# A change to a kernel

A Trainium2 kernel in raw Bass. Each change is traced through the code before it is run; then its result is given, and at the end why.

## The inputs

The reference program's inputs, by name, type and shape:

~~~text
x: float32 [2, 1024, 2048]
ctx_4096: float32 [2, 2048, 2048]
L0_xattn_x1_scale: float32 [1]
L0_xattn_x1_zp: float32 [1]
L0_xattn_x2_scale: float32 [1]
L0_xattn_x2_zp: float32 [1]
L0_ffn_weight: float32 [2048, 2048]
L0_ffn_bias: float32 [2048]
L0_ffn_centroids: float32 [64, 2048]
L0_ffn_assignments: int32 [2048]
~~~

## The kernel

This version passes the check below. Parts that the changes do not touch are left out, as marked.

~~~python
from contextlib import ExitStack
import concourse.bass as bass
from concourse import mybir
ALU = mybir.AluOpType
ACT = mybir.ActivationFunctionType
AX = mybir.AxisListType
F32 = mybir.dt.float32
F16 = mybir.dt.float16
BF16 = mybir.dt.bfloat16
U8 = mybir.dt.uint8
I32 = mybir.dt.int32
P = 128
EPS = 1e-5
# ... lines 14 to 19 left out
def bass_xattn_ffn(nc, x, xT, ctx_t, params, w_t, cent_t, bias_t, assign_b, out_t):
    M, D = x.shape
    B, NT, HALVES, _, KH, _ = ctx_t.shape
    NK = HALVES * KH
    MB = M // B
    C = cent_t.shape[2]
    G = 512
    MT = MB // P
    OT = w_t.shape[0]
    GB, GA = MB // G, M // G
    T_ALL = B * NT
    assert B == 2 and NK * P == D and NT * P == D and OT == NT and MT == 8 and GB == 2
    y_dram = nc.dram_tensor("y_spill", (NT, P, M), F32, kind="Internal").ap()
    with ExitStack() as ctx:
        def sb(name, shape, dt):
            return ctx.enter_context(nc.sbuf_tensor(name, shape, dt))
        def sem(name):
            return ctx.enter_context(nc.semaphore(name))
        XY = sb("XY", [P, NT, M], F32)
        XYh = XY[:, :, :].rearrange("p n m -> p (n m)").bitcast(F16).rearrange("p (n m) -> p n m", n=NT)
        R0 = sb("R0", [P, 2 * NK * MB], U8)
# ... lines 41 to 46 stand in the diff
        acc0 = sb("acc0", [P, MB], F32)
        ident = sb("ident", [P, P], F16)
        onesN = sb("onesN", [P, P], F32)
        ones16 = sb("ones16", [P, P], F16)
        par = sb("par", [P, 4], F32)
        cst = sb("cst", [P, 16], F32)
        flag = sb("flag", [P, 1], I32)
        dparts = sb("dparts", [P, 2, 3], BF16)
# ... lines 55 to 61 stand in the diff
        rsel = sb("rsel", [P, 2, OT], F32)
# ... lines 63 to 69 stand in the diff
        def xs(t):
            return XY[:, bass.ds(2 * (t % XR), 2), MB:2 * MB]
        def xs_part(t, c):
            return XY[:, 2 * (t % XR) + c // 2, MB + (c % 2) * G:MB + (c % 2) * G + G]
        def q1T(b, k):
            if b == 1:
                return q1T1[:, k, :]
            n, h = NT // 2 + k // 2, k % 2
            return XYh[:, n, 2 * MB + h * MB:2 * MB + (h + 1) * MB]
        lnv = RX[:, :].bitcast(F32).rearrange("p (s m) -> p s m", s=4)
        MR, TT, acc1 = lnv[:, 0, :], [lnv[:, 1, :], lnv[:, 2, :]], lnv[:, 3, :]
        accs = [acc0[:, :], acc1]
        w_f = [RC[:, :, :].rearrange("p s n -> p (s n)").bitcast(F32), R0[:, 0:4 * D].bitcast(F32)]
        w_hi = [R0[:, 4 * D + 4 * D * s:4 * D + 4 * D * s + 2 * D].bitcast(F16).rearrange("p (k o) -> p k o", k=NK)
                for s in range(2)]
        w_lo = [R0[:, 6 * D + 4 * D * s:6 * D + 4 * D * s + 2 * D].bitcast(F16).rearrange("p (k o) -> p k o", k=NK)
                for s in range(2)]
        r0_rest = 12 * D
# ... lines 88 to 93 left out
        asg_i = xq[0:C, 0:2 * G].bitcast(I32)
        asg_f, asg_n = acc0[0:C, 0:G], acc0[0:C, G:2 * G]
        t_out = [acc0[:, 0:G], acc0[:, G:2 * G]]
        diag = xq[:, :].rearrange("p (t m) -> p t m", m=P)
        sst = sb("sst", [P, 3, MT], F32)
        qsel = sb("qsel", [P, B * MT], F32)
        hmax = sb("hmax", [P, B, C], F16)
        hall = sb("hall", [P, C], F16)
        csel = sb("csel", [C, 1], F16)
        cidx = sb("cidx", [C, 1], F32)
        cidx_i = sb("cidx_i", [C, 1], I32)
        ps = [ctx.enter_context(nc.psum_tensor(f"ps{i}", [P, G], F32)) for i in range(8)]
        ps_t = [ps[4 + h][:, :].bitcast(F16).rearrange("p (k m) -> p k m", m=P) for h in range(2)]
        (x_in0, x_in1, c_in0, c_in1, par_in, xt_in0, xt_in1, misc_in, asg_in, cent_in, w_in0, w_in1, y_in0, y_in1,
         spilled0, spilled1, stored0, stored1) = [sem(n) for n in (
            "x_in0 x_in1 c_in0 c_in1 par_in xt_in0 xt_in1 misc_in asg_in cent_in w_in0 w_in1 y_in0 y_in1 "
            "spilled0 spilled1 stored0 stored1").split()]
# ... lines 111 to 120 stand in the diff
            "hi_ready lo_ready").split()]
        wmax_ready, wall_ready, wscale_step, wscale_ready, whi_ready, wlo_ready = [
            sem(n) for n in "wmax_ready wall_ready wscale_step wscale_ready whi_ready wlo_ready".split()]
        cmax_ready, call_ready, cscale_step, chi_ready, clo_ready = [
            sem(n) for n in "cmax_ready call_ready cscale_step chi_ready clo_ready".split()]
        (logit_ready, soft_step, shift_ready, exp_ready, hits_ready, count_ready, csel_ready, rows_ready, rsel_ready,
         diag_ready, qb_ready, qbc_ready, onehot_step) = [sem(n) for n in (
            "logit_ready soft_step shift_ready exp_ready hits_ready count_ready csel_ready rows_ready rsel_ready "
            "diag_ready qb_ready qbc_ready onehot_step").split()]
        waited = sem("waited")
        dense_ready, masked_ready, final_step, osc_ready = [
            sem(n) for n in "dense_ready masked_ready final_step osc_ready".split()]
        banks = [[0, 1, 4, 5], [2, 3, 6, 7]]
        def place(o, g):
# ... lines 135 to 140 stand in the diff
                eng.wait_ge(s, value)
        def apart(eng, value):
            if not isinstance(value, int):
                eng.sem_inc(waited)
        def col(n):
            return cst[:, n:n + 1]
        block = ctx.enter_context(nc.Block())
        @block.sync
        def _(sp):
            def load_x(t, s):
                wait(sp, u8_ready, t - XR + 1)
                apart(sp, t)
                wait(sp, x_in[s], 8 * (t - s))
                apart(sp, t)
# ... lines 155 to 192 stand in the diff
                load_ctx(NT + n + 1)
                load_xT(1, n + 1, 1 - p)
            with sp.Fori(0, NT // 2 - 1) as i:
# ... lines 196 to 202 stand in the diff
            sp.dma_start(w_f[1], w_t[1]).then_inc(w_in[1], 16)
            def load_w(o, s):
                wait(sp, wlo_ready, o - 1)
                sp.dma_start(w_f[s], w_t[o]).then_inc(w_in[s], 16)
            def load_y(o, s):
                sp.dma_start(yt[:, s, :], y_dram[o]).then_inc(y_in[s], 16)
            def store(o, s):
                wait(sp, final_step, 2 * GA * (o + 1))
                sp.dma_start(out_t[o], yt[:, s, :]).then_inc(stored[s], 16)
            wait(sp, lo_ready, T_ALL)
            for s in range(2):
                wait(sp, spilled[s], 16 * T_ALL // 2)
# ... lines 215 to 218 left out
            for s in range(2):
                store(s, s)
                wait(sp, stored[s], 16)
                load_y(2 + s, s)
            with sp.Fori(1, OT // 2 - 1) as j:
                for s in range(2):
# ... lines 225 to 227 left out
                    wait(sp, stored[s], 16 * (j + 1))
                    load_y(o + 2, s)
            store(OT - 2, 0)
            for g in range(GA):
                wait(sp, final_step, 2 * (GA * (OT - 1) + g + 1))
                sp.dma_start(out_t[OT - 1, :, g * G:(g + 1) * G], yt[:, 1, g * G:(g + 1) * G]).then_inc(stored[1], 16)
            wait(sp, stored[0], 16 * (OT // 2))
            wait(sp, stored[1], 16 * (OT // 2 - 1 + GA))
        @block.gpsimd
        def _(pool):
            pool.memset(ident[:, :], 0.0).then_inc(consts, 1)
            pool.wait_ge(consts, 1)
            pool.affine_select(out=ident[:, :], in_=ident[:, :], compare_op=ALU.not_equal, fill=1.0,
                               base=0, pattern=[[-1, P]], channel_multiplier=1).then_inc(consts, 1)
            pool.memset(onesN[:, :], 1.0 / D).then_inc(consts, 1)
            pool.memset(ones16[:, :], 1.0).then_inc(consts, 1)
            pool.iota(cidx_i[:, :], pattern=[[0, 1]], base=0, channel_multiplier=1).then_inc(consts, 1)
            pool.wait_ge(consts, 5)
            pool.tensor_copy(cidx[:, :], cidx_i[:, :]).then_inc(consts, 1)
            def over_partitions(o, s):
                wait(pool, wmax_ready, o + 1)
# ... lines 249 to 262 stand in the diff
                for s in range(2):
                    spill_y(1, 2 * i + s, s)
            over_partitions(0, 0)
            pool.wait_ge(cmax_ready, 1)
            pool.partition_all_reduce(wst[:, 2, 1:2], wst[:, 2, 0:1], P, bass.bass_isa.ReduceOp.max).then_inc(call_ready, 1)
            over_partitions(1, 1)
            pool.wait_ge(consts, 6)
            pool.wait_ge(attn_ready, T_ALL * GB)
            pool.wait_ge(varp_ready, GB)
            for h in range(D // G):
                part = slice(h * G, (h + 1) * G)
# ... lines 274 to 277 left out
                pool.tensor_scalar(asg_n, asg_f, 0.0, float(C), ALU.is_lt, ALU.mult).then_inc(onehot_step, 1)
                pool.wait_ge(onehot_step, 5 * h + 2)
                pool.tensor_tensor(asg_f, asg_f, asg_n, ALU.add).then_inc(onehot_step, 1)
                pool.wait_ge(onehot_step, 5 * h + 3)
                pool.tensor_scalar(asg_f, asg_f, 0.0, float(C - 1), ALU.max, ALU.min).then_inc(onehot_step, 1)
                pool.wait_ge(onehot_step, 5 * h + 4)
                pool.tensor_scalar(onehot[:, part], asg_f, cidx[:, 0:1], None, ALU.is_equal).then_inc(onehot_step, 1)
                pool.wait_ge(onehot_step, 5 * h + 5)
            with pool.Fori(1, OT // 2) as j:
                for s in range(2):
# ... lines 288 to 301 stand in the diff
                    apart(act, m)
                    if b == 0:
                        dst = XYh[:, NT // 2 + 4 * h:NT // 2 + 4 * h + 4, 2 * MB:4 * MB].rearrange(
                            "p n (h m) -> p n h m", h=2)[:, :, :, bass.ts(m, P)]
                        src = ps_t[h].rearrange("p (n h) m -> p n h m", h=2)
# ... lines 307 to 323 stand in the diff
                apart(act, j)
                act.activation(TT[s], XY[:, j, b * MB:(b + 1) * MB], ACT.Square).then_inc(sq_ready, 1)
            def high(b, j, s):
                wait(act, xn_ready, b * NT + j + 1)
                apart(act, j)
                act.activation(XYh[:, j, 2 * b * MB:(2 * b + 1) * MB], TT[s], ACT.Copy).then_inc(hi_ready, 1)
            def mean_rows(b):
                for g in range(GB):
                    wait(act, mean_ready, GB * b + g + 1)
                    act.activation(MR[:, g * G:(g + 1) * G], ps[4 + g][:, :], ACT.Copy).then_inc(mu_ready, 1)
# ... lines 334 to 364 stand in the diff
            step0(MT - 2, 0)
            step0(MT - 1, 1, last=True)
            place_q1T(1, 2 * MT - 1, MT - 1)
            mean_rows(0)
# ... lines 369 to 375 stand in the diff
            with act.Fori(1, NT // 4) as i:
                square0(i)
            std_rows(0)
# ... lines 379 to 389 stand in the diff
                wait(act, wscale_ready, o + 1)
                if isinstance(o, int) and o < 2:
                    act.wait_ge(attn_ready, T_ALL * GB)
                elif isinstance(o, int) and o < 4:
                    act.wait_ge(dense_ready, place(o - 2, GA - 1))
                else:
                    act.wait_ge(dense_ready, GA * (o - 1))
                act.activation(w_hi[s].rearrange("p k o -> p (k o)"), w_f[s], ACT.Identity,
                               scale=wst[:, s, 4:5]).then_inc(whi_ready, 1)
# ... lines 399 to 401 left out
            act.activation(c_hi, c_f, ACT.Identity, scale=wst[:, 2, 4:5]).then_inc(chi_ready, 1)
# ... lines 403 to 405 left out
            with act.Fori(3, NT // 2) as i:
# ... lines 407 to 412 left out
            for b in range(B):
                act.wait_ge(shift_ready, b + 1)
                act.activation(soft, soft, ACT.Exp, scale=wst[:, 2, 6:7]).then_inc(exp_ready, 1)
            for r in range(GA):
                act.wait_ge(qb_ready, r + 1)
                act.activation(q_bc[:, r * G:(r + 1) * G], ps[7 - r % 2][:, :], ACT.Copy).then_inc(qbc_ready, 1)
            def mask_rows(o, s):
                wait(act, osc_ready, o + 1)
                for g in range(GA):
# ... lines 422 to 424 left out
                    act.activation(t_out[g % 2], ps[banks[s][g]][:, :], ACT.Identity, scale=osc[:, s, :],
                                   bias=bcol(o)).then_inc(masked_ready, 1)
# ... lines 427 to 439 left out
        def _(dve):
# ... lines 441 to 445 left out
            dve.wait_ge(par_in, 16)
            for a, (s, z, inv, nzi, d) in enumerate(((0, 1, INV_S1, NZI1, D1), (2, 3, INV_S2, NZI2, D2))):
                link(dve.reciprocal(col(inv), par[:, s:s + 1]))
                link(dve.tensor_scalar(col(nzi), par[:, z:z + 1], ZMAX, -ZMAX, ALU.min, ALU.max))
                link(dve.tensor_scalar(col(nzi), col(nzi), ROUND, None, ALU.add))
                link(dve.tensor_scalar(col(nzi), col(nzi), ROUND, -1.0, ALU.subtract, ALU.mult))
                link(dve.scalar_tensor_tensor(out=col(d), in0=col(nzi), scalar=-1.0, in1=par[:, z:z + 1],
                                              op0=ALU.mult, op1=ALU.subtract))
                link(dve.tensor_copy(dres[:, a:a + 1], col(d)))
                for part in range(3):
                    link(dve.tensor_copy(dparts[:, a, part:part + 1], dres[:, a:a + 1]))
                    link(dve.tensor_tensor(dres[:, a:a + 1], dres[:, a:a + 1], dparts[:, a, part:part + 1], ALU.subtract))
            link(dve.tensor_tensor(col(S12), par[:, 0:1], par[:, 2:3], ALU.mult))
            link(dve.tensor_scalar(col(SCRATCH), col(D1), 0.0, None, ALU.not_equal))
            link(dve.tensor_scalar(col(SCRATCH + 1), col(D2), 0.0, None, ALU.not_equal))
            dve.tensor_tensor(flag[:, :], col(SCRATCH), col(SCRATCH + 1), ALU.add).then_inc(const_ready, 1)
            def stats(t, s):
                dve.wait_ge(x_in[s], 8 * (t - s) + 16)
                apart(dve, t)
                for c in range(4):
                    last = dve.bn_stats(bnst[:, s, c, :], xs_part(t, c))
                last.then_inc(stat_step, 1)
# ... lines 468 to 506 stand in the diff
                else:
                    dve.wait_ge(acc_ready, b * NT + n)
                    dve.tensor_tensor(accs[b], accs[b], yv, ALU.add).then_inc(acc_ready, 1)
            def centre(b, j, s):
                dve.wait_ge(spilled[s], 8 * (b * NT + j - s) + 16)
                v = XY[:, j, b * MB:(b + 1) * MB]
                dve.tensor_tensor(v, v, MR, ALU.subtract).then_inc(xc_ready, 1)
            def add_square(b, j, s):
                dve.wait_ge(sq_ready, b * NT + j + 1)
                if isinstance(j, int) and j == 0:
                    dve.tensor_copy(accs[b], TT[s]).then_inc(accv_ready, 1)
                else:
                    dve.wait_ge(accv_ready, b * NT + j)
                    dve.tensor_tensor(accs[b], accs[b], TT[s], ALU.add).then_inc(accv_ready, 1)
            def inverse_std(b):
                base = 4 * b
                for g in range(GB):
                    dve.wait_ge(varp_ready, GB * b + g + 1)
                    last = dve.tensor_scalar(MR[:, g * G:(g + 1) * G], ps[4 + g][:, :], EPS, None, ALU.add)
                last.then_inc(vt_ready, 1)
                dve.wait_ge(vroot_ready, b + 1)
                dve.reciprocal(TT[0], TT[0]).then_inc(r_step, 1)
                dve.wait_ge(r_step, base + 1)
                dve.tensor_tensor(TT[1], TT[0], TT[0], ALU.mult).then_inc(r_step, 1)
                dve.wait_ge(r_step, base + 2)
                dve.scalar_tensor_tensor(out=MR, in0=TT[1], scalar=-0.5, in1=MR, op0=ALU.mult, op1=ALU.mult).then_inc(r_step, 1)
                dve.wait_ge(r_step, base + 3)
                dve.scalar_tensor_tensor(out=MR, in0=MR, scalar=1.5, in1=TT[0], op0=ALU.add, op1=ALU.mult).then_inc(r_step, 1)
                dve.wait_ge(r_step, base + 4)
            def scale_rows(b, j, s):
                wait(dve, hi_ready, b * NT + j - 1)
                wait(dve, lo_ready, b * NT + j - 1)
                dve.scalar_tensor_tensor(out=TT[s], in0=XY[:, j, b * MB:(b + 1) * MB], scalar=XN_SCALE, in1=MR,
                                         op0=ALU.mult, op1=ALU.mult).then_inc(xn_ready, 1)
            def low(b, j, s):
# ... lines 542 to 577 stand in the diff
                    n = 2 * i + p
                    for s in range(2):
                        part(2 * j + p, s)
                    add_attention(1, n, p)
                    add_sum(1, n)
            def centre_part(jj, s):
                j = 2 * jj + s
                centre(0, j, s)
                if isinstance(j, int) and j == 0:
                    return
                add_square(0, j - 1, 1 - s)
            def scale_part(jj, s):
                j = 2 * jj + s
                scale_rows(0, j, s)
                if isinstance(j, int) and j == 0:
# ... lines 593 to 603 left out
            def scale_chain(slot, from_sem, count, step, base):
# ... lines 605 to 608 left out
                dve.tensor_scalar(wbits[:, slot, :], big.bitcast(I32), 0x7F800000, None, ALU.bitwise_and).then_inc(step, 1)
                dve.wait_ge(step, base + 2)
                e = wbits[:, slot, :].bitcast(F32)
                dve.reciprocal(inv_e, e).then_inc(step, 1)
# ... lines 613 to 615 left out
            def scale_w(o, s):
                inv_e, sc = scale_chain(s, wall_ready, o + 1, wscale_step, 3 * o)
                dve.tensor_scalar(sc, inv_e, SPLIT_TOP, None, ALU.mult).then_inc(wscale_ready, 1)
# ... lines 619 to 643 left out
            dve.tensor_scalar(sc, inv_e, SPLIT_TOP, None, ALU.mult).then_inc(cscale_step, 1)
            dve.wait_ge(cscale_step, 4)
            dve.tensor_scalar(wst[:, 2, 6:7], wst[:, 2, 5:6], 1.0 / TEMPERATURE, None, ALU.mult).then_inc(clo_ready, 1)
            low_w(0, 0)
            dve.wait_ge(chi_ready, 1)
            dve.scalar_tensor_tensor(out=c_lo, in0=c_f, scalar=sc, in1=c_hi, op0=ALU.mult, op1=ALU.subtract).then_inc(clo_ready, 1)
            dve.wait_ge(mu_ready, 2 * GB)
# ... lines 651 to 672 left out
            for b in range(B):
# ... lines 674 to 676 left out
                dve.tensor_tensor(sv, lg, wide(mx), ALU.subtract).then_inc(shift_ready, 1)
# ... lines 678 to 685 left out
            dve.wait_ge(onehot_step, 5 * (D // G))
            for t in range(B * MT):
                last = dve.tensor_scalar(diag[:, t, :], ident[:, :], qsel[:, t:t + 1], None, ALU.mult)
            last.then_inc(diag_ready, 1)
            dve.wait_ge(count_ready, 1)
            dve.tensor_scalar(csel[:, :], ps[6][0:C, 0:1], 0.0, None, ALU.is_gt).then_inc(csel_ready, 1)
            dve.wait_ge(misc_in, 16)
            dve.wait_ge(rows_ready, 1)
            dve.tensor_copy(rsel[:, 0, :], ps[6][:, 64:64 + OT]).then_inc(rsel_ready, 1)
            dve.wait_ge(rsel_ready, 1)
            dve.tensor_tensor(rsel[:, 1, :], rsel[:, 0, :], bias_sb[:, :], ALU.mult).then_inc(rsel_ready, 1)
            dve.wait_ge(rsel_ready, 2)
            dve.wait_ge(qbc_ready, GA)
            def out_scale(o, s):
# ... lines 700 to 702 left out
                dve.tensor_tensor(osc[:, s, :], wst[:, s, 5:6], r, ALU.mult).then_inc(osc_ready, 1)
            def finish(o, s):
                dve.wait_ge(y_in[s], 16 * (o // 2 + 1))
                for g in range(GA):
                    n = GA * o + g
                    dve.wait_ge(masked_ready, n + 1)
                    dve.tensor_tensor(t_out[g % 2], t_out[g % 2], q_bc[:, g * G:(g + 1) * G], ALU.mult).then_inc(final_step, 1)
                    dve.wait_ge(final_step, 2 * n + 1)
                    yv = yt[:, s, g * G:(g + 1) * G]
                    dve.tensor_tensor(yv, yv, t_out[g % 2], ALU.add).then_inc(final_step, 1)
# ... lines 713 to 721 left out
                finish_and_next(s, s)
            with dve.Fori(1, OT // 2 - 1) as j:
                for s in range(2):
                    finish_and_next(2 * j + s, s)
            for s in range(2):
# ... lines 727 to 785 stand in the diff
                with pe.If(fraction != 0):
                    part(True)
# ... lines 788 to 796 stand in the diff
                for t in range(MT):
                    acc = ps[6 + b][:, t * C:(t + 1) * C]
                    for k in range(NK):
                        hi = XYh[:, k, 2 * b * MB + t * P:2 * b * MB + (t + 1) * P]
                        lo = XYh[:, k, (2 * b + 1) * MB + t * P:(2 * b + 1) * MB + (t + 1) * P]
                        ch, cl = c_hi[:, k * C:(k + 1) * C], c_lo[:, k * C:(k + 1) * C]
                        pe.matmul(acc, hi, ch, start=(k == 0), stop=False)
                        pe.matmul(acc, hi, cl, start=False, stop=False)
                        last = pe.matmul(acc, lo, ch, start=False, stop=(k == NK - 1))
                last.then_inc(logit_ready, 1)
            def dense(s, g, follow=False):
                b, mg = g // GB, g % GB
                acc = ps[banks[s][g]][:, :]
                for k in range(NK):
                    if follow:
                        pe.wait_ge(lo_ready, NT + k + 1)
                    hi = XYh[:, k, 2 * b * MB + mg * G:2 * b * MB + (mg + 1) * G]
# ... lines 814 to 816 left out
                    last = pe.matmul(acc, w_lo[s][:, k, :], hi, start=False, stop=(k == NK - 1))
                last.then_inc(dense_ready, 1)
# ... lines 819 to 830 left out
            pe.matmul(ps[6][0:C, 0:1], hall[:, :], ones16[:, 0:1], start=True, stop=True).then_inc(count_ready, 1)
            pe.wait_ge(csel_ready, 1)
            pe.wait_ge(onehot_step, 5 * (D // G))
            for o in range(OT):
                last = pe.matmul(ps[6][:, 64 + o:65 + o], onehot[:, o * P:(o + 1) * P], csel[:, :], start=True, stop=True)
            last.then_inc(rows_ready, 1)
            pe.wait_ge(diag_ready, 1)
            pe.wait_ge(rsel_ready, 1)
            for r in range(GA):
                wait(pe, qbc_ready, r - 1)
                for c in range(G // P):
                    last = pe.matmul(ps[7 - r % 2][:, c * P:(c + 1) * P], ones16[:, :], diag[:, r * (G // P) + c, :],
                                     start=True, stop=True)
                last.then_inc(qb_ready, 1)
# ... lines 845 to 854 left out
def kernel(x, ctx_4096, L0_xattn_x1_scale, L0_xattn_x1_zp, L0_xattn_x2_scale, L0_xattn_x2_zp,
# ... lines 856 to 859 left out
    b, rows, d = x.shape
# ... lines 861 to 882 left out
~~~

## The check

Each version is built for the chip and then run in the instruction-level simulator with its race detector on. The run must end, and the outputs must be finite and agree with the reference within bounds. A version can fail by a data race, a semaphore race, a deadlock, NaN or inf, wrong values, a read of memory that it has not written, or a refusal by the build. The simulator fills memory that was never written with NaN and refuses most reads of bytes that still belong to an earlier tile. The race detector takes semaphore waits and drains, with what follows from them, as order. Queue order serves between TensorE's matmuls and transposes, except in the row-tile case below; on another engine it does not order a compute instruction's write after an earlier compute instruction's read, whatever the distance. It also counts as data races, when nothing orders them, two engines on one PSUM bank and 32-partition quadrant, reads included; two matmuls from different row tiles of one tiling mode into one bank and quadrant; and two Pool instructions in which different Q7 cores both read or both write the same 16 partitions, the cores being counted from each operand's start partition. A wait on an engine's compute instruction covers its earlier compute instructions. Most reads of SBUF or PSUM bytes last written under another tensor's name are refused, padding included.

## Change 1, to the kernel above

~~~diff
--- before.py
+++ after.py
@@ -41,6 +41,8 @@
         RX = sb("RX", [P, 2 * D * 4], U8)
         xu8 = sb("xu8", [P, D], U8)
         xq = sb("xq", [P, D], F16)
+        xu = [xu8[:, :], RX[:, 0:D]]
+        xqs = [xq[:, :], RX[:, 2 * D:4 * D].bitcast(F16)]
         RC = sb("RC", [P, 2, KH * P * 4], U8)
         cu8 = sb("cu8", [P, 2, KH * P], U8)
         RQ = sb("RQ", [P, 2 * NK * P * 2], U8)
@@ -55,7 +57,7 @@
         dres = sb("dres", [P, 2], F32)
         bnst = sb("bnst", [P, 2, 4, 6], F32)
         mv = sb("mv", [P, 2, 2], F32)
-        vst = sb("vst", [P, 2, 6], F32)
+        vst = sb("vst", [P, 4, 2], F32)
         bias_sb = sb("bias_sb", [P, OT], F32)
         wst = sb("wst", [P, 3, 8], F32)
         wbits = sb("wbits", [P, 3, 1], I32)
@@ -63,7 +65,9 @@
         osc = sb("osc", [P, 2, 1], F32)
         ctx_f = [RC[:, h, :].bitcast(F32).rearrange("p (k n) -> p k n", k=KH) for h in range(2)]
         cu = [cu8[:, h, :].rearrange("p (k n) -> p k n", k=KH) for h in range(2)]
-        q2 = RQ[:, :].bitcast(F16).rearrange("p (s k n) -> p s k n", s=2, k=NK)
+        q2_a = RQ[:, :].bitcast(F16).rearrange("p (s k n) -> p s k n", s=2, k=NK)
+        q2_b = RX[:, 2 * D * 2:].bitcast(F16).rearrange("p (s k n) -> p s k n", s=2, k=NK)
+        q2 = [q2_a[:, 0], q2_a[:, 1], q2_b[:, 0], q2_b[:, 1]]
         q1T1 = R0[:, :].bitcast(F16).rearrange("p (k m) -> p k m", k=NK)
         yt = RX[:, :].bitcast(F32).rearrange("p (s d) -> p s d", s=2)
         XR = 4
@@ -111,10 +115,11 @@
         x_in, c_in, w_in, y_in, stored = [x_in0, x_in1], [c_in0, c_in1], [w_in0, w_in1], [y_in0, y_in1], [stored0, stored1]
         xt_in, spilled = [xt_in0, xt_in1], [spilled0, spilled1]
         consts, const_step, const_ready = [sem(n) for n in "consts const_step const_ready".split()]
-        stat_step, var_ready, root_ready, rstd_step, norm_ready, u8_ready, xq_ready, tp_ready, q1_ready = [
-            sem(n) for n in "stat_step var_ready root_ready rstd_step norm_ready u8_ready xq_ready tp_ready q1_ready".split()]
-        cu8_ready, q2_ready, attn_ready, y_ready, acc_ready = [
-            sem(n) for n in "cu8_ready q2_ready attn_ready y_ready acc_ready".split()]
+        stat_step, var_ready, root_ready, rstd_step, inv_ready, norm_ready, u8_ready, xq_ready, tp_ready, q1_ready = [
+            sem(n) for n in "stat_step var_ready root_ready rstd_step inv_ready norm_ready u8_ready xq_ready tp_ready q1_ready".split()]
+        cu8_ready0, cu8_ready1, q2_ready, attn_ready, y_ready, acc_ready = [
+            sem(n) for n in "cu8_ready0 cu8_ready1 q2_ready attn_ready y_ready acc_ready".split()]
+        cu8_ready = [cu8_ready0, cu8_ready1]
         (mean_ready, mu_ready, xc_ready, sq_ready, accv_ready, varp_ready, vt_ready, vroot_ready, r_step, xn_ready, hi_ready,
          lo_ready) = [sem(n) for n in (
             "mean_ready mu_ready xc_ready sq_ready accv_ready varp_ready vt_ready vroot_ready r_step xn_ready "
@@ -135,6 +140,12 @@
             if isinstance(o, int) and o < 2:
                 return 1 + 2 * o + g if g < GB else 3 + 2 * o + g
             return GA * o + g + 1
+        PEEL = 4
+        assert MT == 2 * PEEL
+        def group_no(b, n, g):
+            if b == 0 and isinstance(n, int) and n < PEEL:
+                return PEEL * g + n + 1
+            return GB * (b * NT + n) + g + 1
         INV_S1, INV_S2, S12, NZI1, NZI2, D1, D2, SCRATCH = range(8)
         def wait(eng, s, value):
             if not (isinstance(value, int) and value <= 0):
@@ -155,38 +166,37 @@
                 sp.dma_start(xs(t), x[bass.ts(t, P), :].rearrange("p (h m) -> p h m", h=2)).then_inc(x_in[s], 16)
             def load_ctx(T):
                 for h in range(2):
-                    wait(sp, cu8_ready, 2 * T - 1 + h)
+                    wait(sp, cu8_ready[h], T)
                     sp.dma_start(ctx_f[h], ctx_all[T, h]).then_inc(c_in[h], 16)
             ctx_all = ctx_t.rearrange("b n h p k m -> (b n) h p k m")
             xT_v = xT.rearrange("(n p) m -> n p m", p=P)
             def load_xT(b, n, s):
                 sp.dma_start(XY[:, n, b * MB:(b + 1) * MB], xT_v[n, :, b * MB:(b + 1) * MB]).then_inc(xt_in[s], 16)
             sp.dma_start(par[:, :], params).then_inc(par_in, 16)
-            load_x(0, 0)
-            load_x(1, 1)
-            load_ctx(0)
-            load_xT(0, 0, 0)
-            with sp.Fori(1, XR // 2) as j:
-                for s in range(2):
-                    load_x(2 * j + s, s)
-            with sp.Fori(XR // 2, MT // 2) as j:
-                for s in range(2):
-                    load_x(2 * j + s, s)
+            for j in range(PEEL):
+                load_x(2 * j, 0)
+                load_x(2 * j + 1, 1)
+                load_ctx(j)
+            for n in range(PEEL):
+                load_xT(0, n, n % 2)
             load_x(MT, 0)
+            load_x(MT + 1, 1)
             sp.dma_start(bias_sb[:, :], bias_t).then_inc(misc_in, 16)
-            def feed0(i, s, last=False):
-                for p in range(2):
-                    n = 2 * i + p
-                    load_ctx(n + 1)
-                    if p == 0 and not last:
-                        load_x(MT + i + 1, 1 - s)
-                    if not (last and p == 1):
-                        load_xT(0, n + 1, 1 - p)
-            with sp.Fori(0, MT // 2 - 1) as j:
+            def feed0(i, s, rows=True, last=False):
+                for p in range(1 if last else 2):
+                    load_ctx(2 * i + 2 + p)
+                if rows:
+                    load_x(MT + i + 2, s)
+                if not last:
+                    for p in range(2):
+                        load_xT(0, 2 * i + 2 + p, p)
+            load_x(MT + 2, 0)
+            feed0(1, 1)
+            with sp.Fori(1, MT // 2 - 1) as j:
                 for s in range(2):
                     feed0(2 * j + s, s)
-            feed0(MT - 2, 0)
-            feed0(MT - 1, 1, last=True)
+            feed0(MT - 2, 0, rows=False)
+            feed0(MT - 1, 1, rows=False, last=True)
             wait(sp, attn_ready, NT * GB)
             load_xT(1, 0, 0)
             def feed1(n, p):
@@ -196,7 +206,8 @@
                 for p in range(2):
                     feed1(2 * i + p, p)
             feed1(NT - 2, 0)
-            wait(sp, cu8_ready, 2 * T_ALL)
+            for h in range(2):
+                wait(sp, cu8_ready[h], T_ALL)
             sp.dma_start(w_f[0], w_t[0]).then_inc(w_in[0], 16)
             wait(sp, attn_ready, T_ALL * GB)
             sp.dma_start(c_f, cent_t.rearrange("p k c -> p (k c)")).then_inc(cent_in, 16)
@@ -249,14 +260,14 @@
                 apart(pool, o)
                 pool.partition_all_reduce(wst[:, s, 1:2], wst[:, s, 0:1], P, bass.bass_isa.ReduceOp.max).then_inc(wall_ready, 1)
             def spill_y(b, n, s):
-                wait(pool, y_ready, (b * NT + n + 1) * GB)
+                wait(pool, y_ready, group_no(b, n, GB - 1))
                 apart(pool, n)
                 wait(pool, spilled[s], 8 * (b * NT + n - s))
                 apart(pool, n)
                 pool.dma_start(y_dram[n, :, b * MB:(b + 1) * MB], XY[:, n, b * MB:(b + 1) * MB]).then_inc(spilled[s], 16)
-            for s in range(2):
-                spill_y(0, s, s)
-            with pool.Fori(1, NT // 2) as i:
+            for n in range(PEEL):
+                spill_y(0, n, n % 2)
+            with pool.Fori(PEEL // 2, NT // 2) as i:
                 for s in range(2):
                     spill_y(0, 2 * i + s, s)
             with pool.Fori(0, NT // 2) as i:
@@ -288,14 +299,14 @@
                     over_partitions(2 * j + s, s)
         @block.scalar
         def _(act):
-            def root(t, s):
-                wait(act, var_ready, t + 1)
-                act.activation(vst[:, s, 1:2], vst[:, s, 0:1], ACT.Sqrt).then_inc(root_ready, 1)
+            def root(t, s, tiles=1):
+                wait(act, var_ready, t + tiles)
+                act.activation(vst[:, 1, s:s + tiles], vst[:, 0, s:s + tiles], ACT.Sqrt).then_inc(root_ready, tiles)
             def to_u8(t, s):
                 wait(act, norm_ready, t + 1)
-                wait(act, xq_ready, t)
+                wait(act, xq_ready, t - 1)
                 apart(act, t)
-                act.activation(xu8[:, :].rearrange("p (h m) -> p h m", h=2), xs(t), ACT.Identity, bias=par[:, 1:2]).then_inc(u8_ready, 1)
+                act.activation(xu[s].rearrange("p (h m) -> p h m", h=2), xs(t), ACT.Identity, bias=par[:, 1:2]).then_inc(u8_ready, 1)
             def place_q1T(b, t, m):
                 for h in range(2):
                     wait(act, tp_ready, 2 * t + h + 1)
@@ -307,17 +318,17 @@
                     else:
                         dst, src = q1T1[:, 8 * h:8 * h + 8, bass.ts(m, P)], ps_t[h]
                     act.activation(dst, src, ACT.Copy).then_inc(q1_ready, 1)
-            def dequant_ctx(T, p):
+            def dequant_ctx(T, slot, free):
                 for h in range(2):
-                    wait(act, cu8_ready, 2 * T + h + 1)
+                    wait(act, cu8_ready[h], T + 1)
                     if h == 0:
-                        wait(act, attn_ready, (T - 1) * GB)
-                    act.activation(q2[:, p, KH * h:KH * (h + 1), :], cu[h], ACT.Identity, bias=col(NZI2)).then_inc(q2_ready, 1)
-            def quant_ctx(T):
-                for h in range(2):
+                        wait(act, attn_ready, free)
+                    act.activation(q2[slot][:, KH * h:KH * (h + 1), :], cu[h], ACT.Identity, bias=col(NZI2)).then_inc(q2_ready, 1)
+            def quant_ctx(T, halves=(0, 1)):
+                for h in halves:
                     act.wait_ge(c_in[h], 16 * (T + 1))
                     wait(act, q2_ready, 2 * T - 1 + h)
-                    act.activation(cu[h], ctx_f[h], ACT.Identity, scale=col(INV_S2), bias=par[:, 3:4]).then_inc(cu8_ready, 1)
+                    act.activation(cu[h], ctx_f[h], ACT.Identity, scale=col(INV_S2), bias=par[:, 3:4]).then_inc(cu8_ready[h], 1)
             def square(b, j, s):
                 wait(act, xc_ready, b * NT + j + 1)
                 wait(act, accv_ready, b * NT + j - 1)
@@ -334,31 +345,31 @@
             def std_rows(b):
                 wait(act, vt_ready, b + 1)
                 act.activation(TT[0], MR, ACT.Sqrt).then_inc(vroot_ready, 1)
+            act.wait_ge(par_in, 16)
             act.wait_ge(const_ready, 1)
-            root(0, 0)
-            root(1, 1)
-            to_u8(0, 0)
-            dequant_ctx(0, 0)
-            def rows(t, s):
-                root(t + 1, 1 - s)
-                to_u8(t, s)
-                place_q1T(0, t - 1, t - 1)
-            rows(1, 1)
-            with act.Fori(1, MT // 2) as j:
-                for s in range(2):
-                    rows(2 * j + s, s)
-            def step0(i, s, last=False):
+            for j in range(PEEL):
+                root(2 * j, 0, 2)
+                quant_ctx(j, halves=(1,))
+                to_u8(2 * j, 0)
+                to_u8(2 * j + 1, 1)
+                dequant_ctx(j, j, 0)
+                place_q1T(0, 2 * j, 2 * j)
+                place_q1T(0, 2 * j + 1, 2 * j + 1)
+            def step0(i, s, last=False, peeled=False):
                 if not last:
                     root(MT + i + 1, 1 - s)
                 to_u8(MT + i, s)
-                if isinstance(i, int) and i == 0:
-                    place_q1T(0, MT - 1, MT - 1)
-                else:
-                    place_q1T(1, MT + i - 1, i - 1)
-                dequant_ctx(2 * i + 1, 1)
-                dequant_ctx(2 * i + 2, 0)
-            for s in range(2):
-                step0(s, s)
+                for p in range(2):
+                    if not (last and p == 1):
+                        T = 2 * i + 2 + p
+                        quant_ctx(T, halves=(1,))
+                        dequant_ctx(T, (2 * s + 2 + p) % 4, group_no(0, T - 4, 1) + (not peeled))
+                    if p == 0:
+                        place_q1T(1, MT + i - 1, i - 1)
+            root(MT, 0)
+            root(MT + 1, 1)
+            to_u8(MT, 0)
+            step0(1, 1, peeled=True)
             with act.Fori(1, MT // 2 - 1) as j:
                 for s in range(2):
                     step0(2 * j + s, s)
@@ -369,7 +380,7 @@
             def square0(i):
                 for p in range(2):
                     quant_ctx(NT + 2 * i + p + 1)
-                    dequant_ctx(NT + 2 * i + p + 1, 1 - p)
+                    dequant_ctx(NT + 2 * i + p + 1, 1 - p, GB * (NT + 2 * i + p))
                     for s in range(2):
                         square(0, 4 * i + 2 * p + s, s)
             square0(0)
@@ -379,11 +390,11 @@
             with act.Fori(0, NT // 4 - 1) as i:
                 for p in range(2):
                     quant_ctx(NT + NT // 2 + 2 * i + p + 1)
-                    dequant_ctx(NT + NT // 2 + 2 * i + p + 1, 1 - p)
+                    dequant_ctx(NT + NT // 2 + 2 * i + p + 1, 1 - p, GB * (NT + NT // 2 + 2 * i + p))
                     for s in range(2):
                         high(0, 4 * i + 2 * p + s, s)
             quant_ctx(T_ALL - 1)
-            dequant_ctx(T_ALL - 1, 1)
+            dequant_ctx(T_ALL - 1, 1, GB * (T_ALL - 2))
             for s in range(4):
                 high(0, NT - 4 + s, s % 2)
             def high_w(o, s):
@@ -468,39 +479,44 @@
                 dve.wait_ge(stat_step, 2 * t + 1)
                 apart(dve, t)
                 dve.bn_aggr(mv[:, s, :], bnst[:, s, :, :].rearrange("p a b -> p (a b)")).then_inc(stat_step, 1)
-                dve.wait_ge(stat_step, 2 * t + 2)
-                dve.tensor_scalar(vst[:, s, 0:1], mv[:, s, 1:2], EPS, None, ALU.add).then_inc(var_ready, 1)
-            def normalise(t, s):
-                v, r, y, a = [vst[:, s, n:n + 1] for n in range(4)]
-                dve.wait_ge(root_ready, t + 1)
-                dve.reciprocal(y, r).then_inc(rstd_step, 1)
-                dve.wait_ge(rstd_step, 4 * t + 1)
-                dve.scalar_tensor_tensor(out=a, in0=y, scalar=v, in1=y, op0=ALU.mult, op1=ALU.mult).then_inc(rstd_step, 1)
-                dve.wait_ge(rstd_step, 4 * t + 2)
-                dve.tensor_scalar(a, a, -0.5, 1.5, ALU.mult, ALU.add).then_inc(rstd_step, 1)
-                dve.wait_ge(rstd_step, 4 * t + 3)
-                dve.scalar_tensor_tensor(out=a, in0=a, scalar=y, in1=col(INV_S1), op0=ALU.mult, op1=ALU.mult).then_inc(rstd_step, 1)
-                dve.wait_ge(rstd_step, 4 * t + 4)
-                dve.tensor_scalar(xs(t), xs(t), mv[:, s, 0:1], a, ALU.subtract, ALU.mult).then_inc(norm_ready, 1)
-            def to_f16(t):
+            def variance(t, s, tiles=1):
+                dve.wait_ge(stat_step, 2 * (t + tiles))
+                dve.tensor_scalar(vst[:, 0, s:s + tiles], mv[:, s:s + tiles, 1], EPS, None, ALU.add).then_inc(var_ready, tiles)
+            def inverse_root(t, s, tiles=1):
+                v, r, y, a = [vst[:, n, s:s + tiles] for n in range(4)]
+                dve.wait_ge(root_ready, t + tiles)
+                dve.reciprocal(y, r).then_inc(rstd_step, tiles)
+                dve.wait_ge(rstd_step, 4 * t + tiles)
+                dve.tensor_tensor(a, y, y, ALU.mult).then_inc(rstd_step, tiles)
+                dve.wait_ge(rstd_step, 4 * t + 2 * tiles)
+                dve.scalar_tensor_tensor(out=a, in0=a, scalar=-0.5, in1=v, op0=ALU.mult, op1=ALU.mult).then_inc(rstd_step, tiles)
+                dve.wait_ge(rstd_step, 4 * t + 3 * tiles)
+                dve.scalar_tensor_tensor(out=a, in0=a, scalar=1.5, in1=y, op0=ALU.add, op1=ALU.mult).then_inc(rstd_step, tiles)
+                dve.wait_ge(rstd_step, 4 * t + 4 * tiles)
+                dve.tensor_scalar(a, a, col(INV_S1), None, ALU.mult).then_inc(inv_ready, tiles)
+            def normalise(t, s, tiles=1):
+                dve.wait_ge(inv_ready, t + tiles)
+                dve.tensor_scalar(xs(t), xs(t), mv[:, s, 0:1], vst[:, 3, s:s + 1], ALU.subtract, ALU.mult).then_inc(norm_ready, 1)
+            def to_f16(t, s):
                 dve.wait_ge(u8_ready, t + 1)
-                wait(dve, tp_ready, 2 * t)
-                dve.tensor_scalar(xq[:, :], xu8[:, :], col(NZI1), None, ALU.add).then_inc(xq_ready, 1)
+                wait(dve, tp_ready, 2 * t - 2)
+                dve.tensor_scalar(xqs[s], xu[s], col(NZI1), None, ALU.add).then_inc(xq_ready, 1)
             def quant_ctx(T):
-                for h in range(2):
-                    dve.wait_ge(c_in[h], 16 * (T + 1))
-                    wait(dve, q2_ready, 2 * T - 1 + h)
-                    dve.tensor_scalar(cu[h], ctx_f[h], col(INV_S2), par[:, 3:4], ALU.mult, ALU.add).then_inc(cu8_ready, 1)
+                dve.wait_ge(c_in[0], 16 * (T + 1))
+                wait(dve, q2_ready, 2 * T - 1)
+                dve.tensor_scalar(cu[0], ctx_f[0], col(INV_S2), par[:, 3:4], ALU.mult, ALU.add).then_inc(cu8_ready[0], 1)
+            def add_group(b, n, g, bank, p):
+                dve.wait_ge(attn_ready, group_no(b, n, g))
+                if g == 0:
+                    dve.wait_ge(xt_in[p], 8 * (b * NT + n - p) + 16)
+                yv = XY[:, n, b * MB + g * G:b * MB + (g + 1) * G]
+                dve.scalar_tensor_tensor(out=yv, in0=ps[bank][:, :], scalar=col(S12), in1=yv,
+                                         op0=ALU.mult, op1=ALU.add).then_inc(y_ready, 1)
             def add_attention(b, n, p):
                 for g in range(GB):
-                    dve.wait_ge(attn_ready, GB * (b * NT + n) + g + 1)
-                    if g == 0:
-                        dve.wait_ge(xt_in[p], 8 * (b * NT + n - p) + 16)
-                    yv = XY[:, n, b * MB + g * G:b * MB + (g + 1) * G]
-                    dve.scalar_tensor_tensor(out=yv, in0=ps[2 * p + g][:, :], scalar=col(S12), in1=yv,
-                                             op0=ALU.mult, op1=ALU.add).then_inc(y_ready, 1)
+                    add_group(b, n, g, 2 * p + g, p)
             def add_sum(b, n):
-                dve.wait_ge(y_ready, GB * (b * NT + n + 1))
+                dve.wait_ge(y_ready, group_no(b, n, GB - 1))
                 yv = XY[:, n, b * MB:(b + 1) * MB]
                 if isinstance(n, int) and n == 0:
                     dve.tensor_copy(accs[b], yv).then_inc(acc_ready, 1)
@@ -542,36 +558,56 @@
                 dve.wait_ge(hi_ready, b * NT + j + 1)
                 dve.tensor_tensor(XYh[:, j, (2 * b + 1) * MB:(2 * b + 2) * MB], TT[s],
                                   XYh[:, j, 2 * b * MB:(2 * b + 1) * MB], ALU.subtract).then_inc(lo_ready, 1)
-            stats(0, 0)
-            stats(1, 1)
-            normalise(0, 0)
-            quant_ctx(0)
-            def rows(t, s):
-                stats(t + 1, 1 - s)
-                to_f16(t - 1)
-                normalise(t, s)
-            rows(1, 1)
-            with dve.Fori(1, MT // 2) as j:
-                for s in range(2):
-                    rows(2 * j + s, s)
+            for j in range(PEEL):
+                t = 2 * j
+                stats(t, 0)
+                stats(t + 1, 1)
+                variance(t, 0, 2)
+                quant_ctx(j)
+                inverse_root(t, 0, 2)
+                normalise(t, 0, 2)
+                normalise(t + 1, 1)
+                to_f16(t, 0)
+                to_f16(t + 1, 1)
+            for n in range(PEEL):
+                add_group(0, n, 0, n, n % 2)
+            for s in range(2):
+                stats(MT + s, s)
+                variance(MT + s, s)
+            inverse_root(MT, 0)
+            normalise(MT, 0)
             def step0(i, s, last=False):
                 if not last:
                     stats(MT + i + 1, 1 - s)
-                to_f16(MT + i - 1)
+                    variance(MT + i + 1, 1 - s)
+                to_f16(MT + i - 1, 1 - s)
+                inverse_root(MT + i, s)
                 normalise(MT + i, s)
                 for p in range(2):
                     n = 2 * i + p
-                    quant_ctx(n + 1)
+                    if not (last and p == 1):
+                        quant_ctx(n + 2)
                     add_attention(0, n, p)
                     add_sum(0, n)
-            for s in range(2):
-                step0(s, s)
+                    if last and p == 0:
+                        to_f16(2 * MT - 1, 1)
+            for n in range(2):
+                add_group(0, n, 1, n, n)
+                add_sum(0, n)
+            stats(MT + 2, 0)
+            variance(MT + 2, 0)
+            to_f16(MT, 0)
+            inverse_root(MT + 1, 1)
+            normalise(MT + 1, 1)
+            for n in range(2, PEEL):
+                quant_ctx(n + 2)
+                add_group(0, n, 1, n, n - 2)
+                add_sum(0, n)
             with dve.Fori(1, MT // 2 - 1) as j:
                 for s in range(2):
                     step0(2 * j + s, s)
             step0(MT - 2, 0)
             step0(MT - 1, 1, last=True)
-            to_f16(2 * MT - 1)
             dve.wait_ge(mu_ready, GB)
             def half1(i, j, part):
                 for p in range(2):
@@ -727,59 +763,79 @@
                 finish_and_next(OT - 2 + s, s, more=False)
         @block.tensor
         def _(pe):
-            def transposes(t):
+            def transposes(t, s):
                 pe.wait_ge(xq_ready, t + 1)
                 for h in range(2):
                     wait(pe, q1_ready, 2 * t - 1 + h)
                     for k in range(8):
-                        last = pe.transpose(ps_t[h][:, k, :], xq[:, (8 * h + k) * P:(8 * h + k + 1) * P], ident[:, :])
+                        last = pe.transpose(ps_t[h][:, k, :], xqs[s][:, (8 * h + k) * P:(8 * h + k + 1) * P], ident[:, :])
                     last.then_inc(tp_ready, 1)
-            def attention(b, n, p, frac):
+            def group(b, n, g, slot, bank, frac):
+                acc, qt = ps[bank][:, :], q2[slot]
+                if frac:
+                    for k in range(NK):
+                        qm = q1T(b, k)[:, g * G:(g + 1) * G]
+                        for c in range(3):
+                            one = dparts[:, 0, c:c + 1].to_broadcast([P, G])
+                            two = dparts[:, 1, c:c + 1].to_broadcast([P, P])
+                            pe.matmul(acc, qt[:, k, :], one, start=(k == 0 and c == 0), stop=False)
+                            pe.matmul(acc, two, qm, start=False, stop=False)
+                            for e in range(3):
+                                pe.matmul(acc, dparts[:, 1, e:e + 1].to_broadcast([P, P]), one, start=False, stop=False)
+                for k in range(NK):
+                    last = pe.matmul(acc, qt[:, k, :], q1T(b, k)[:, g * G:(g + 1) * G],
+                                     start=(k == 0 and not frac), stop=(k == NK - 1))
+                last.then_inc(attn_ready, 1)
+            def attention(b, n, p, slot, frac, between=None):
                 T = b * NT + n
                 pe.wait_ge(q2_ready, 2 * T + 2)
                 for g in range(GB):
                     wait(pe, y_ready, GB * (T - 2) + g + 1)
-                    acc = ps[2 * p + g][:, :]
-                    if frac:
-                        for k in range(NK):
-                            qm = q1T(b, k)[:, g * G:(g + 1) * G]
-                            for c in range(3):
-                                one = dparts[:, 0, c:c + 1].to_broadcast([P, G])
-                                two = dparts[:, 1, c:c + 1].to_broadcast([P, P])
-                                pe.matmul(acc, q2[:, p, k, :], one, start=(k == 0 and c == 0), stop=False)
-                                pe.matmul(acc, two, qm, start=False, stop=False)
-                                for e in range(3):
-                                    pe.matmul(acc, dparts[:, 1, e:e + 1].to_broadcast([P, P]), one, start=False, stop=False)
-                    for k in range(NK):
-                        last = pe.matmul(acc, q2[:, p, k, :], q1T(b, k)[:, g * G:(g + 1) * G],
-                                         start=(k == 0 and not frac), stop=(k == NK - 1))
-                    last.then_inc(attn_ready, 1)
+                    group(b, n, g, slot, 2 * p + g, frac)
+                    if g == 0 and between:
+                        between()
             def mean(b, done, s, count):
                 for g in range(GB):
                     if g == 0:
                         pe.wait_ge(done, count)
                     pe.matmul(ps[4 + g][:, :], onesN[:, :], accs[b][:, g * G:(g + 1) * G], start=True, stop=True).then_inc(s, 1)
             pe.wait_ge(consts, 4)
-            for t in range(MT - 1):
-                transposes(t)
+            for t in range(PEEL):
+                transposes(t, t % 2)
             def batch0(frac):
-                def step0(i):
-                    transposes(MT - 1 + i)
-                    if isinstance(i, int) and i == 0:
-                        pe.wait_ge(q1_ready, 2 * MT)
-                    attention(0, 2 * i, 0, frac)
-                    attention(0, 2 * i + 1, 1, frac)
-                step0(0)
-                with pe.Fori(1, MT) as i:
-                    step0(i)
+                for n in range(PEEL):
+                    if n == 0:
+                        pe.wait_ge(q1_ready, 2 * PEEL)
+                    pe.wait_ge(q2_ready, 2 * n + 2)
+                    group(0, n, 0, n, n, frac)
+                    transposes(PEEL + n, n % 2)
+                pe.wait_ge(q1_ready, 2 * MT)
+                for n in range(PEEL):
+                    pe.wait_ge(y_ready, n + 1)
+                    group(0, n, 1, n, n, frac)
+                    if n == 1:
+                        transposes(MT, 0)
+                def step0(i, s, last=False):
+                    attention(0, 2 * i, 0, 2 * s, frac)
+                    transposes(MT + i - 1, 1 - s)
+                    attention(0, 2 * i + 1, 1, 2 * s + 1, frac,
+                              between=(lambda: transposes(2 * MT - 1, 1)) if last else None)
+                with pe.Fori(1, MT // 2 - 1) as j:
+                    for s in range(2):
+                        step0(2 * j + s, s)
+                step0(MT - 2, 0)
+                step0(MT - 1, 1, last=True)
             def batch1(frac):
-                with pe.Fori(0, NT // 4) as i:
+                pe.wait_ge(q1_ready, 4 * MT)
+                attention(1, 0, 0, 0, frac, between=lambda: mean(0, acc_ready, mean_ready, NT))
+                attention(1, 1, 1, 1, frac)
+                with pe.Fori(1, NT // 4) as i:
                     for p in range(2):
-                        attention(1, 2 * i + p, p, frac)
+                        attention(1, 2 * i + p, p, p, frac)
                 mean(0, accv_ready, varp_ready, NT)
                 with pe.Fori(NT // 4, NT // 2) as i:
                     for p in range(2):
-                        attention(1, 2 * i + p, p, frac)
+                        attention(1, 2 * i + p, p, p, frac)
             pe.wait_ge(const_ready, 1)
             fraction = pe.value_load(flag[0:1, 0:1], min_val=0, max_val=2)
             def either(part):
@@ -788,9 +844,6 @@
                 with pe.Else():
                     part(False)
             either(batch0)
-            transposes(2 * MT - 1)
-            pe.wait_ge(q1_ready, 4 * MT)
-            mean(0, acc_ready, mean_ready, NT)
             either(batch1)
             mean(1, acc_ready, mean_ready, 2 * NT)
             def logits(b):
~~~

### Trace

1. Hunks, in order.
- Buffers: second `xu`/`xqs` slots sit in `RX` bytes 0..2047 and 4096..8191. `q2_b` sits in `RX` bytes 8192..16383, giving four `q2` slots. `vst` becomes `[P,4,2]`.
- Semaphores: `cu8_ready` splits per half and `inv_ready` is new. `group_no` numbers the peeled groups of n=0..3.
- SP: loads are reordered; four `load_xT(0, n, n % 2)` come in a row.
- Pool: `spill_y` uses `group_no`.
- ACT: paired `root`, two-slot `to_u8`, half 1 of the context quantisation, four-slot `dequant_ctx`.
- DVE: `variance`, `inverse_root` and `normalise` are split, and `add_group` is new.
- PE: batch 0 is peeled, banks 0..3 taking g=0 and then g=1; `mean(0)` moves inside `attention(1,0)`.

Sizes: D=2048, NT=NK=16, MB=1024, MT=8, GB=2.

2. Are the `RX` aliases safe? MR is bytes 0..4095, TT[0] 4096..8191, TT[1] 8192..12287, acc1 12288..16383. MR's first writer is `mean_rows(0)`, after `mean_ready`. `mean(0)` stands after `pe.wait_ge(q1_ready, 4 * MT)`, so tile 15 has passed through `xu`, `xqs` and its transposes. TT is written after `xc_ready`, hence after `mu_ready`; the last `q2[2]` reader, attention(0,14), precedes `mean` on PE. acc1 is written by `add_sum(1,0)`, behind the attn_ready value of group (1,0,1), while `q2[3]` was last read by attention(0,15). All three are ordered. The bytes keep the tensor name `RX`.

3. Numbering. Peeled attn/y counts: (0,0,0)=1 .. (0,3,0)=4, then (0,0,1)=5 .. (0,3,1)=8. Attention T=4 waits `GB * (T - 2) + g + 1` = 5 for bank 0, last read by add (0,0,1), count 5. Its g=1 waits 6 for bank 1, and T=5 waits 7 and 8 for banks 2 and 3. T=6 waits 9, group (4,0). These agree.
`dequant_ctx`: the peeled T=4 waits 5 and T=5 waits 6, slots 0 and 1. In the loop at i=2, n is an expression, so T=6 waits 2*2+2+1=7, exactly the count of (0,2,1). T=7 waits 9, at least 8. The `+ (not peeled)` is what saves T=6. T=16 (i=7) goes to slot 0 after 27, and T=12 finished at 26.

4. Does the peel deadlock? PE needs `q1_ready` 8 (places 0..3) and q2_ready 2 for group (0,0); ACT rounds j=0,1 supply both. transposes(4) then follows, needed by place 4, after dequant(2). group (2,0) needs q2_ready 6, from dequant(2), issued before place 4. group (3,0) needs 8, from dequant(3), before place 6. No cycle. Only columns 0..511 of q1T are read for g=0, which are places 0..3.

5. Middle trip i: ACT's dequant(2i+3) waits 4i+1, group (2i,0), whose q2 came from ACT trip i-1. DVE's `quant_ctx(2i+3)` waits q2_ready 4i+5, the first half of dequant(2i+2), which waits attn 4i-1. PE's transposes(MT+i-1) need xq_ready MT+i, given early in DVE trip i. At i=7, `to_f16(15)` follows add_attention(14), and PE asks for it after group (15,0). The trip closes.

6. Two-slot staging: `wait(act, xq_ready, t - 1)` covers to_f16(t-2), and `wait(dve, tp_ready, 2 * t - 2)` covers transposes(t-2). Both match slot t%2.

7. DVE statistics: does `stats(t+2)` overwrite `mv` while `normalise` reads it? In the peel, `to_f16(t+1)` waits u8_ready t+2, which ACT raised after norm_ready t+2. In later trips `add_sum` waits on a later DVE instruction's `y_ready`. Reads are therefore ordered. `rstd_step` gains 4*tiles per call, so 4t+tiles up to 4t+4*tiles fit.

8. `cu8_ready[0]` is raised by DVE through T=16, then by ACT from T=17; ACT has waited for 17 in dequant(16) before that. The switch is ordered. `load_ctx` waits T per half, which frees `ctx_f[h]`.

9. SP semaphores. `load_x` keeps `wait(sp, x_in[s], 8 * (t - s))`, so tiles 0 and 2 never share `x_in0` in flight. `load_xT` has no such wait:
`for n in range(PEEL): load_xT(0, n, n % 2)`
issues n=0,1,2,3 with nothing between. n=0 and n=2 both raise `xt_in0`; n=1 and n=3 both raise `xt_in1`. The reader is `dve.wait_ge(xt_in[p], 8 * (b * NT + n - p) + 16)`, which is 16 for n=0 and 16 for n=1. Can other increments meet this 16? The Trainium skill (DMA: Bandwidth & Descriptors) states that a DMA's +1s come from up to 16 engines finishing independently, and that two DMAs in flight sharing one semaphore let the later one's early increments fill the earlier one's count. Ten from n=0 and six from n=2 make 16.

10. Does something else order n=0 before n=2? On SP, the last waits before the four loads are those of load_ctx(3) and load_x(7), all on DMAs issued before load_xT(0,0). On DVE, `add_group(0, 0, 0, 0, 0)` follows only peeled x and ctx work, and stats(8), whose load is issued after the four, comes later. Nothing closes it.

11. The old order put a consumed context between same-parity rows: load_xT(0,2) stood after load_ctx(2), which waited for the quantisation of ctx(1), itself loaded after load_xT(0,0). Completion of a later DMA does not establish the earlier one's on the chip, but the old program did have that intervening chain. The new loop has removed it. In the new `feed0`, load_xT(0,4) follows load_ctx(5), which waits on ctx 4, issued after rows 0..3; so the later rows keep such a chain. Only the first four lack one.

12. `spill_y`: peeled counts are 5..8, the loop starts at n=4 with 10, and (4,1) has 10. Spills keep their same-semaphore wait.

13. PSUM: transposes use banks 4 and 5 behind q1_ready; `mean(0)` uses them after `q1_ready` 32. Closed.

14. Weighing: slots, counts and order hold. The fault met first should be the wait of 16 on `xt_in0` (and on `xt_in1`), which two DMAs in flight can fill. That is a semaphore race, with a data race on row 0 as its consequence. The doubt is whether the detector takes increments from one SP queue as ordered; the explicit waits on `x_in` and `spilled` suggest it does not. Forecast: a semaphore race report.

Verdict before the run: it fails with a semaphore race (chance of passing: 39 in 100).

### Result

The version failed with a semaphore race.

~~~text
SemaphoreRace: DVE (I-1799) waits for semaphore $105 xt_in0 >= 16, which can be met by SP (I-85) (incremented it to 16) and also by SP (I-87) (incremented it to 32): on hardware the wait may pass after either.
~~~

## Trying a fix

Steps 9 and 10 found this fault. The message's `SP (I-85)` is likely `load_xT(0, 0, 0)` and `SP (I-87)` `load_xT(0, 2, 0)`: both add 16 to `xt_in0`, and nothing keeps the second behind the first, or behind `DVE (I-1799)` waiting for 16.

~~~diff
--- before.py
+++ after.py
@@ -172,4 +172,6 @@
             xT_v = xT.rearrange("(n p) m -> n p m", p=P)
             def load_xT(b, n, s):
+                wait(sp, xt_in[s], 8 * (b * NT + n - s))
+                apart(sp, n)
                 sp.dma_start(XY[:, n, b * MB:(b + 1) * MB], xT_v[n, :, b * MB:(b + 1) * MB]).then_inc(xt_in[s], 16)
             sp.dma_start(par[:, :], params).then_inc(par_in, 16)
~~~

Every row load now waits until all earlier loads on its semaphore have landed: 16 before row 2, also on `xt_in1` before row 3, and 128 before row 0 of batch 1. So no count can be filled early. Each SP wait asks only for DMAs already issued, so it adds no cycle. The risks are the additional register waits in the loops, whose form copies `load_x`, and a race hidden elsewhere in the large change. Chance of passing: 76 in 100.

The patched version passed the check.

The run confirms that awaiting the earlier row removes the reported race and that the added SP waits do not deadlock; the patched version was not run on a chip. The patch cures the fault. It also holds rows from 4 on, where step 11's chain remained, and no run tested those waits alone. It gives up keeping two row loads of one semaphore in flight. The printed code shows no further place to mend.

## Why change 1 failed

The message and the Trainium skill, DMA: Bandwidth & Descriptors, give the rule: two DMAs in flight on one semaphore can fill each other's count. A chip could therefore add into a row 0 that has not fully landed.

Before the change, `load_x(MT, 0)` also stood ahead of row 2. It waited for x tiles 2, 4 and 6, which SP had issued after row 0. That chain, or the context chain of step 11, is likely what the detector accepted.

The trace in hindsight. The forecast was right. Steps 9 and 10 decided it.

Step 11 names a chain that was lost (the x tiles gave another) but is too broad in "Completion of a later DMA does not establish the earlier one's on the chip". The skill page's counterexample is a later k = 1 DMA. Here the row and context tiles both span 128 partitions, so k = 16, and each engine's semaphore write lands after its earlier writes.

The result settles step 14's doubt: for two SP DMAs in flight on one semaphore, queue order does not keep the later one's increments from meeting the earlier one's wait. The patched version passed, so the data race named there as a consequence does not remain, and the check found no second fault behind the first.

To carry over. When DMA loads are moved into a back-to-back run, check for each semaphore they share, where a wait asks for the earlier load's count and not for the total, that the earlier load's full count is awaited, directly or through a consumer, or covered by a chain like those before the change, before the next load on it is issued.
